# A change to a kernel

A Trainium2 kernel in raw Bass. Each change is traced through the code before it is run; then its result is given, and at the end why.

## The inputs

From the reference program:

~~~python
kernel_name = 'mk_xattn_ffn_d2_seqx_r4_4afe63'
~~~

The reference program's inputs, by name, type and shape:

~~~text
x: float32 [16, 128, 512]
ctx_1024: float32 [16, 128, 256]
fside_BxSx2_0: float32 [16, 128, 2]
L0_xattn_Wq: float32 [512, 2048]
L0_xattn_Wk: float32 [256, 2048]
L0_xattn_Wv: float32 [256, 2048]
L0_xattn_Wo: float32 [2048, 512]
L0_xattn_gq: float32 [128]
L0_xattn_gk: float32 [128]
L0_ffn_W1: float32 [1024, 512]
L0_ffn_b1: float32 [1024]
L0_ffn_W2: float32 [1024, 1024]
L0_ffn_b2: float32 [1024]
L0_ffn_W3: float32 [512, 1024]
L0_ffn_b3: float32 [512]
L1_xattn_Wq: float32 [512, 512]
L1_xattn_Wkv: float32 [256, 1024]
L1_xattn_Wout: float32 [512, 512]
L1_xattn_bout: float32 [512]
L1_ffn_W_q: float32 [512, 128]
L1_ffn_keys: float32 [2, 64, 64]
L1_ffn_down_embed: float32 [1024, 512]
L1_ffn_up_embed: float32 [1024, 512]
L1_ffn_gate_w: float32 [512, 2048]
L1_ffn_up_w: float32 [512, 2048]
L1_ffn_down_w: float32 [2048, 512]
~~~

## The kernel

This version passes the check below. Parts that the changes do not touch are left out, as marked.

~~~python
from contextlib import ExitStack
import concourse.bass as bass
from concourse import mybir
ALU = mybir.AluOpType
ACT = mybir.ActivationFunctionType
AX = mybir.AxisListType
F32 = mybir.dt.float32
F32R = mybir.dt.float32r
I32 = mybir.dt.int32
U32 = mybir.dt.uint32
P = 128
T = 2048
NB = 16
DM = 512
KD = DM // P
# ... lines 16 to 21 left out
def spots_of(start, text):
    words = text.split()
    out, at = {}, int(1024 * start)
    for name, kb in zip(words[::2], words[1::2]):
        out[name] = at
        at += int(1024 * float(kb))
    return out
# ... lines 29 to 31 left out
def product(pe, out, pairs, first=True, last=True):
    terms = [t for a, b in pairs for t in part_products(a, b)]
    for n, (st, mv) in enumerate(terms):
        mm = pe.matmul(out, st, mv, start=first and n == 0, stop=last and n == len(terms) - 1)
    return mm
def rsqrt_steps(dve, then, out, v, t_a):
    then(dve.tensor_scalar(out.bitcast(I32), v.bitcast(I32), -0.5, float(RSQRT_MAGIC), ALU.mult, ALU.add))
    for n in range(3):
        then(dve.tensor_tensor(t_a, out, out, ALU.mult))
        then(dve.scalar_tensor_tensor(t_a, t_a, -0.5, v, ALU.mult, ALU.mult))
        last = dve.scalar_tensor_tensor(out, t_a, 1.5, out, ALU.add, ALU.mult)
# ... lines 43 to 45 left out
def norm_statistics(dve, then, tiles, x, bn, mv, ln, ln_t):
    for b in range(tiles.start, tiles.stop):
        stats = dve.bn_stats(bn[:, b, :], x[:, b, :])
    then(stats)
    for b in range(tiles.start, tiles.stop):
        stats = dve.bn_aggr(mv[:, b, :], bn[:, b, :])
    then(stats)
# ... lines 53 to 59 stand in the diff
    PIECES_OF_X = (slice(0, 1), slice(1, 2), slice(2, 4), slice(4, 8), slice(8, 12), slice(12, NB))
    spots = spots_of(0, """wq0_hi 8 wq0_lo 8 wq1_hi 8 wq1_lo 8 wk0_hi 4 wk0_lo 4 wk1_hi 4 wk1_lo 4 wv0_hi 4 wv0_lo 4
# ... lines 62 to 68 stand in the diff
        return place(name, shape, dtype, spots[name])
    def parts(name, shape):
        return sb(name + "_hi", shape, F32R), sb(name + "_lo", shape, F32R)
    wqp = [parts(f"wq{g}", [P, KD, G * D]) for g in range(2)]
    wkp = [parts(f"wk{g}", [P, KC, G * D]) for g in range(2)]
    wvp = [parts(f"wv{g}", [P, KC, G * D]) for g in range(2)]
    wop = [parts(f"wo{g}", [P, G, DM]) for g in range(2)]
    stage = [sb(f"stage{i}", [P, 2048], F32) for i in range(3)]
    xres = sb("xres", [P, NB, DM], F32)
    x_in = sb("x_in", [P, DM], F32)
    xn = sb("xn", [P, DM], F32)
    xTp = parts("xT", [P, KD, P])
# ... lines 81 to 88 left out
    prob = [sb(f"prob{g}", [P, G, P], F32) for g in range(2)]
    pT_sb = [sb(f"pT_sb{g}", [P, G * P], F32) for g in range(2)]
# ... lines 91 to 99 stand in the diff
    constants = sb("constants", [P, 3, 2 * G], F32)
# ... lines 101 to 107 stand in the diff
        mixed oT_hi oT_lo""".split()]
    PIECES = ("wq0", "wq1", "wk0", "wk1", "wv0", "wv1", "wo0", "wo1")
    names += [f"{n}_{what}" for n in PIECES for what in ("hi", "cut")]
    S = {n: sem("a_" + n) for n in names}
    def at(n, s):
        return S[n], s + 1
    def there(s):
        return not isinstance(s, int) or 0 <= s < STEPS
    def flat(w):
        return w[:].rearrange("p k w -> p (k w)")
    HOME = {"wq": wqp, "wk": wkp, "wv": wvp, "wo": wop}
    DONE_BY = {"wq0": "q_made0", "wq1": "q_made1", "wk0": "k_made0", "wk1": "k_made1", "wv0": "v_made0", "wv1": "v_made1",
                "wo0": "y_begun", "wo1": "y_ready"}
    def later_tiles(first):
        return xres[:].rearrange("p b d -> p (b d)")[:, first * DM:(first + 4) * DM]
    LANDS = ({"wq0": stage[0][:], "wk": stage[1][:], "wv": stage[2][:], "wq1": later_tiles(4), "wo0": later_tiles(8),
# ... lines 124 to 137 left out
    def split_hi(act, n, h):
# ... lines 139 to 141 left out
        act.activation(home(n, 0), staged(n, h), ACT.Copy).then_inc(S[f"{n}_hi"], 1)
    def split_lo(engine, n, h):
        engine.wait_ge(S[f"{n}_hi"], h + 1)
        engine.tensor_tensor(home(n, 1), staged(n, h), home(n, 0), ALU.subtract).then_inc(S[f"{n}_cut"], 1)
# ... lines 146 to 149 left out
    def all_steps(engine, step, **in_first_half):
        for s in range(FIRST, LOOP0):
            step(s, **in_first_half)
        with engine.Fori(LOOP0, END0) as s:
            step(s, **in_first_half)
        for s in range(END0, LOOP1):
            step(s)
        with engine.Fori(LOOP1, END1) as s:
            step(s)
        for s in range(END1, LAST):
            step(s)
    def sync(sp, ahead):
        x_tiles = x.rearrange("(b p) d -> p b d", p=P)
# ... lines 163 to 173 stand in the diff
            row = sp.snap(((s + NB) % NB) * P)
            sp.dma_start(ctx_in[:], ctxT[:, :, bass.ds(row, P)]).then_inc(S["ctx_loaded"], 16)
        def store(s):
            row, col = sp.snap((s - NB) * P), sp.snap((s - NB) * DM)
            sp.wait_ge(S["y_added"], s + 1)
            sp.dma_start(x1[bass.ds(row, P), :], xres[:].rearrange("p b d -> p (b d)")[:, bass.ds(col, DM)]).then_inc(S["stored"], 16)
        def step(s, second_half=True, storing=True):
            now = s if isinstance(s, int) else None
            if now == FIRST:
                load_res(0)
                load_ctx(0)
                sp.dma_start(ident[:], ident_in).then_inc(S["ident_loaded"], 16)
                load_res(1)
# ... lines 187 to 194 stand in the diff
                store(s - 1)
            if now is not None and AHEAD_FROM <= now < STEPS - 1:
# ... lines 197 to 202 stand in the diff
                    load_res(i)
        for s in range(FIRST, LOOP0):
            step(s, second_half=False, storing=False)
# ... lines 206 to 212 stand in the diff
            step(s)
    def gpsimd(pool, ahead):
        def fetch(n, h, after=()):
            q, k, v, o = (w[h].rearrange("(k p) w -> p k w", p=P) for w in (wq, wk, wv, wo))
            src = {"wq0": q[:, :, 0:G * D], "wq1": q[:, :, G * D:W], "wv": v, "wk": k, "wo0": o[:, 0:G], "wo1": o[:, G:2 * G]}[n]
# ... lines 218 to 220 left out
        def split_ctx(s):
            pool.wait_ge(*at("ctx_hi", s))
            pool.tensor_tensor(ctxp[1][:], ctx_in[:], ctxp[0][:], ALU.subtract).then_inc(S["ctx_split"], 1)
# ... lines 224 to 230 left out
        def root(s):
            pool.wait_ge(*at("stats_ready", s))
            pool.tensor_tensor(ln_t[:], mv[:, 1:2], constants[:, 2, 0:1], ALU.add).then_inc(S["ln_eps"], 1)
            pool.wait_ge(*at("ln_eps", s))
            pool.tensor_tensor(mv[:, 1:2], ln_t[:], constants[:, 1, 0:1], ALU.pow).then_inc(S["ln_ready"], 1)
        def step(s, roots=False):
            now = s if isinstance(s, int) else None
            if now == FIRST:
                for n in ("wq0", "wk", "wq1", "wv", "wo0", "wo1"):
                    fetch(n, 0)
                for i, value in enumerate((D * EPS, -0.5, EPS)):
                    pool.memset(constants[:, i, :], value).then_inc(S["set"], 1)
                pool.wait_ge(S["set"], 3)
                root(0)
                split_ctx(0)
                root(1)
            if there(s):
                means(s, 0)
            if now is not None and AHEAD_FROM < now < STEPS:
                ahead["gpsimd"](pool, now)
            if now == NB - 1:
                split_lo(pool, "wq0", 1)
                fetch("wq1", 1, after=[("wq0", 2)])
                split_lo(pool, "wv0", 1)
            if there(s):
                means(s, 1)
            if now != FIRST and there(s + 1):
                split_ctx(s + 1)
            if roots and now != FIRST:
                root(s + 2)
            if now == 0:
                fetch("wq0", 1, after=[("wq0", 1)])
                fetch("wv", 1, after=[("wk0", 1), ("wk1", 1)])
                fetch("wk", 1, after=[("wv0", 1), ("wv1", 1)])
            if now == NB - 1:
                fetch("wo0", 1, after=[("wk0", 2), ("wk1", 2)])
                fetch("wo1", 1, after=[("wq1", 2)])
        all_steps(pool, step, roots=True)
    def tensor(pe, ahead):
        def turn(out_bank, src, what):
            for j in range(4):
                t = pe.transpose(bank[out_bank][:, j * P:(j + 1) * P], src[:, j * P:(j + 1) * P], ident[:])
            t.then_inc(S[what], 1)
        def turn_x(s):
            if isinstance(s, int) and s == 0:
                pe.wait_ge(S["ident_loaded"], 16)
            pe.wait_ge(*at("xn_ready", s))
# ... lines 278 to 283 stand in the diff
            product(pe, bank[(7, 3)[g]][:], pairs).then_inc(S[f"q_made{g}"], 1)
        def keys(s, g):
            if isinstance(s, int) and s == 0 and g == 0:
                pe.wait_ge(*at("ctx_split", 0))
            new_weights(pe, s, f"wk{g}")
            pairs = [((ctxp[0][:, k, :], ctxp[1][:, k, :]), (wkp[g][0][:, k, :], wkp[g][1][:, k, :])) for k in range(KC)]
            product(pe, bank[(4, 5)[g]][:], pairs).then_inc(S[f"k_made{g}"], 1)
        def values(s, g):
            if g == 0:
                pe.wait_ge(*at("ctx_split", s))
# ... lines 294 to 297 left out
            new_weights(pe, s, f"wv{g}")
# ... lines 299 to 321 left out
        def turn_p(s, g):
# ... lines 323 to 325 left out
            turn((0, 3)[g], flat(prob[g]), f"p_turned{g}")
# ... lines 327 to 334 left out
        def output(s, g):
            pe.wait_ge(*at(f"oT_lo{g}", s))
            new_weights(pe, s, f"wo{g}")
# ... lines 338 to 348 stand in the diff
                if now == STEPS:
                    ahead["hidden1"](pe, 0, 2)
# ... lines 351 to 390 left out
                ahead["turn_x"](pe, 0, 1)
            if there(s):
# ... lines 393 to 405 stand in the diff
                act.wait_ge(*at("v_made1", s - 1))
            act.activation(ctxp[0][:], ctx_in[:], ACT.Copy).then_inc(S["ctx_hi"], 1)
# ... lines 408 to 418 left out
        def copy_v(s, g):
            act.wait_ge(*at(f"v_made{g}", s))
            act.activation(v_sb[g][:], bank[(6, 3)[g]][:], ACT.Copy).then_inc(S[f"v_copied{g}"], 1)
        def copy_qT(s, g):
            act.wait_ge(*at(f"q_turned{g}", s))
            act.activation(qT_sb[g][:], bank[(1, 0)[g]][:], ACT.Copy).then_inc(S[f"qT_copied{g}"], 1)
# ... lines 425 to 429 left out
                                   accum_out=den[g][:, 0, j:j + 1])
            a.then_inc(S[f"exped{g}"], 1)
# ... lines 432 to 438 stand in the diff
            if there(s) and now != 0:
                copy_v(s, 0)
# ... lines 441 to 462 left out
                split_hi(act, "wv0", 1)
            if now == FIRST:
# ... lines 465 to 471 stand in the diff
            if there(s):
                square_q(s, 1)
# ... lines 474 to 497 left out
            if now == STEPS - 2:
                ahead["split_x_hi"](act, 0, 1)
# ... lines 500 to 506 stand in the diff
            chain[0] = chain[0] + 1
            ins.then_inc(S["s_turn"], 1)
            dve.wait_ge(S["s_turn"], chain[0])
        def statistics(s):
            if isinstance(s, int):
                for i in {0: (0,), 1: (1,), 2: (2,), 4: (3, 4, 5)}.get(s, ()):
                    dve.wait_ge(S[f"xres_loaded{i}"], 16)
            if isinstance(s, int) and s == 1:
# ... lines 515 to 537 stand in the diff
        def norm_k(s, g):
            dve.wait_ge(*at(f"rms_ready{g}", s))
            dve.tensor_tensor(k_sb[g][:].rearrange("p (h d) -> p h d", h=G),
                              bank[(4, 5)[g]][:].rearrange("p (h d) -> p h d", h=G),
                              rms[g][:, 0, G:2 * G].unsqueeze(2).to_broadcast([P, G, D]), ALU.mult
                              ).then_inc(S[f"k_normed{g}"], 1)
        def copy_kT(s, g):
            dve.wait_ge(*at(f"k_turned{g}", s))
            dve.tensor_scalar(kT_sb[g][:], bank[(6, 1)[g]][:], gqk[:, 2:3], None, ALU.mult).then_inc(S[f"kT_copied{g}"], 1)
        def maxima(s, g):
# ... lines 548 to 550 left out
            dve.scalar_tensor_tensor(mx[g][:, 1, :], mx[g][:, 0, :], -1.0, rms[g][:, 0, 0:G], ALU.mult, ALU.mult
                                     ).then_inc(S[f"bias_ready{g}"], 1)
        def normalise(s, g):
            dve.wait_ge(*at(f"exped{g}", s))
            then(dve.reciprocal(den[g][:, 1, :], den[g][:, 0, :]))
            dve.tensor_tensor(prob[g][:], prob[g][:], den[g][:, 1, :].unsqueeze(2).to_broadcast([P, G, P]),
                              ALU.mult).then_inc(S[f"normed{g}"], 1)
# ... lines 558 to 560 left out
        def split_o(s, g):
            dve.wait_ge(*at(f"oT_hi{g}", s))
            dve.tensor_tensor(flat(oTp[g][1]), bank[(0, 6)[g]][:], flat(oTp[g][0]), ALU.subtract).then_inc(S[f"oT_lo{g}"], 1)
        def add_y(s):
            dve.wait_ge(*at("y_ready", s))
            r = xres[:].rearrange("p b d -> p (b d)")[:, bass.ds((s % NB) * DM, DM)]
            dve.tensor_tensor(r, r, bank[0][:], ALU.add).then_inc(S["y_added"], 1)
        def step(s, first_half=False):
            now = s if isinstance(s, int) else None
            dve.sem_clear(S["s_turn"])
            chain[0] = 0
            if there(s - 1):
# ... lines 573 to 580 stand in the diff
                split_lo(dve, "wv0", 0)
                split_lo(dve, "wv1", 0)
# ... lines 583 to 610 left out
            if now == STEPS - 1:
                ahead["layer_norm"](dve, 0, 2)
# ... lines 613 to 622 left out
            if now == STEPS - 1:
                ahead["split_x_lo"](dve, 0, 2)
                ahead["layer_norm"](dve, 0, 3)
# ... lines 626 to 632 stand in the diff
            if there(s):
                copy_kT(s, 0)
# ... lines 635 to 652 left out
            if now == FIRST:
                dve.wait_ge(S["g_loaded"], 32)
# ... lines 655 to 660 left out
        all_steps(dve, step, first_half=True)
    return S, {"sync": sync, "gpsimd": gpsimd, "tensor": tensor, "scalar": scalar, "vector": vector}
def l0_ffn(place, sem, bank, ident, A, x1, w1, b1, w2, b2, w3, b3, x2):
    HID = 1024
    KH = HID // P
    CH = 512
    NC, TPC = T // CH, CH // P
# ... lines 668 to 670 left out
    spots = spots_of(0, "xT_hi 8 xT_lo 8 h1_hi 16 h1_lo 16 " + " ".join(f"w2{n}_hi 4 w2{n}_lo 4" for n in range(6))
# ... lines 672 to 674 left out
    def sb(name, shape, dtype):
        return place("f_" + name, shape, dtype, spots[name])
# ... lines 677 to 682 left out
    x_in = [sb(f"x_in{i}", [P, DM], F32) for i in range(2)]
    res = [sb(f"res{i}", [P, DM], F32) for i in range(2)]
    xTp = parts("xT", [P, KD, CH])
# ... lines 686 to 690 left out
    bn = sb("bn", [P, 6], F32)
    mv = sb("mv", [P, 2, 2], F32)
# ... lines 693 to 697 left out
    S = {n: sem("f_" + n) for n in names}
# ... lines 699 to 726 left out
    def split_hi(act, i):
# ... lines 728 to 730 left out
        act.activation(home(i, 0), raw(i), ACT.Copy).then_inc(S["w_hi"], 1)
    def split_lo(pool, i):
        pool.wait_ge(S["w_hi"], i + 1)
        pool.tensor_tensor(home(i, 1), raw(i), home(i, 0), ALU.subtract).then_inc(S["w_cut"], 1)
    def load_x(sp, c, j):
        row = sp.snap((c * TPC + j) * P)
        if not (isinstance(c, int) and c == 0 and j < 2):
            sp.wait_ge(S["xT_turned"], tile_of(c, j) - 2)
        sp.dma_start(x_in[j % 2][:], x1[bass.ds(row, P), :]).then_inc(S[f"x_loaded{j % 2}"], 16)
# ... lines 740 to 745 left out
    def loads_ahead(sp, s):
        if s == AHEAD_FROM:
            sp.wait_ge(A["stored"], 16 * 8)
            fetch(sp, 0)
            fetch(sp, 1)
        if s == AHEAD_FROM + 3:
            sp.wait_ge(A["stored"], 16 * 11)
# ... lines 753 to 761 left out
    def sync(sp, ahead):
        def load_res(c, j, first=False, last=False):
            row = sp.snap((c * TPC + j) * P)
            if last and j >= 2:
                sp.wait_ge(S["xT_turned"], tile_of(c, j))
            elif not (first and j < 2):
                sp.wait_ge(S[f"stored{j % 2}"], 16 * (2 * c + j // 2))
            there, _ = kept_there(c, j, last)
            sp.dma_start(kept_in(j, last)[:], x1[bass.ds(row, P), :]).then_inc(there, 16)
        def store(c, j, last=False):
            row = sp.snap((c * TPC + j) * P)
            sp.wait_ge(S["y_added"], tile_of(c, j))
            sp.dma_start(x2[bass.ds(row, P), :], kept_in(j, last)[:]).then_inc(S[f"stored{j % 2}"], 16)
        def step(c, first=False):
            load_res(c, 0, first)
            load_res(c, 1, first)
            for j in range(TPC):
                load_x(sp, c + 1, j)
            for j in range(TPC):
                store(c, j)
                if j + 2 < TPC:
                    load_res(c, j + 2, first)
        sp.wait_ge(A["stored"], 16 * NB)
        sp.dma_start(b3r[:], b3).then_inc(S["b3_loaded"], 16)
        step(0, first=True)
# ... lines 787 to 795 left out
        for i in range(2):
            sp.wait_ge(S[f"stored{i}"], 16 * 2 * NC)
    def root(pool, c, j):
        pool.wait_ge(S["stats_ready"], tile_of(c, j))
        pool.tensor_tensor(rooted[:, j % 2:j % 2 + 1], mv[:, j % 2, 1:2], constants[:, 0:1], ALU.add).then_inc(S["eps_added"], 1)
        pool.wait_ge(S["eps_added"], tile_of(c, j))
        pool.tensor_tensor(mv[:, j % 2, 1:2], rooted[:, j % 2:j % 2 + 1], constants[:, 1:2], ALU.pow).then_inc(S["ln_ready"], 1)
    def gpsimd_ahead(pool, s):
        if s == AHEAD_FROM + 1:
            pool.memset(constants[:, 0:1], EPS).then_inc(S["set"], 1)
            pool.memset(constants[:, 1:2], -0.5).then_inc(S["set"], 1)
# ... lines 807 to 810 left out
        if s == 2 * NB - 4:
            pool.wait_ge(S["set"], 2)
# ... lines 813 to 823 left out
        def step(c, first=False, last=False):
            if not first:
                add_bias(c - 1, 2)
                add_bias(c - 1, 3)
            add_bias(c, 0, last)
            add_bias(c, 1, last)
            if not last and not first:
                for j in range(TPC):
                    root(pool, c + 1, j)
# ... lines 833 to 840 left out
        step(0, first=True)
# ... lines 842 to 848 left out
    def turn_x(pe, c, j):
        pe.wait_ge(S["xn_ready"], tile_of(c, j))
        if not (isinstance(c, int) and c == 0 and j < 2):
            pe.wait_ge(S["xT_lo"], tile_of(c, j) - 2)
        for k in range(KD):
            t = pe.transpose(tile_bank(c, j)[:, k * P:(k + 1) * P], x_in[j % 2][:, k * P:(k + 1) * P], ident[:])
        t.then_inc(S["xT_turned"], 1)
    def hidden1(pe, c, m):
# ... lines 857 to 859 left out
        if m == 0:
            pe.wait_ge(S["xT_lo"], tile_of(c, TPC - 1))
# ... lines 862 to 890 left out
        def step(c, first=False, last=False):
            for m in range(BEGUN if first else 0, KH):
                hidden1(pe, c, m)
            for m in range(KH):
                hidden2(c, m, first)
                if m > 0:
                    output(c, m - 1, first)
                if not last and m in (2, 6):
                    turn_x(pe, c + 1, m // 2 - 1)
                    turn_x(pe, c + 1, m // 2)
                if last:
                    ahead["tensor"](pe, m)
            output(c, KH - 1, first)
        step(0, first=True)
# ... lines 905 to 907 left out
    def split_x_hi(act, c, j):
        act.wait_ge(S["xT_turned"], tile_of(c, j))
        out = xTp[0][:, :, j * P:(j + 1) * P]
        act.activation(out, tile_bank(c, j).rearrange("p (k t) -> p k t", k=KD), ACT.Copy).then_inc(S["xT_hi"], 1)
    def hidden_hi(act, c, layer, m):
        if isinstance(c, int) and c == 0 and m == 0:
            if layer == 0:
                act.wait_ge(S["b12_loaded"], 32)
            else:
                act.wait_ge(A["stored"], 16 * NB)
# ... lines 918 to 925 left out
        def step(c, first=False, last=False):
            for m in range(4 if first else 0, KH):
                hidden_hi(act, c, 0, m)
                if first:
                    for i in SLOTS.get((0, m), ()):
                        split_hi(act, i)
                if last:
                    ahead["scalar"](act, 0, m)
            for m in range(KH):
                hidden_hi(act, c, 1, m)
                if first:
                    for i in SLOTS.get((1, m), ()):
                        split_hi(act, i)
                if last:
                    ahead["scalar"](act, 1, m)
                if not last and m in (2, 6):
                    split_x_hi(act, c + 1, m // 2 - 1)
                    split_x_hi(act, c + 1, m // 2)
        step(0, first=True)
# ... lines 945 to 948 left out
    def statistics(dve, c, j):
        dve.wait_ge(S[f"x_loaded{j % 2}"], 16 * (2 * c + j // 2 + 1))
        if not (isinstance(c, int) and c == 0 and j == 0):
            dve.wait_ge(S["stats_ready"], tile_of(c, j) - 1)
        dve.bn_stats(bn[:], x_in[j % 2][:]).then_inc(S["s_turn"], 1)
        chain[0] = chain[0] + 1
        dve.wait_ge(S["s_turn"], chain[0])
        dve.bn_aggr(mv[:, j % 2, :], bn[:]).then_inc(S["stats_ready"], 1)
    def layer_norm(dve, c, j):
        dve.wait_ge(S["ln_ready"], tile_of(c, j))
        dve.tensor_scalar(x_in[j % 2][:], x_in[j % 2][:], mv[:, j % 2, 0:1], mv[:, j % 2, 1:2], ALU.subtract, ALU.mult
                          ).then_inc(S["xn_ready"], 1)
    def split_x_lo(dve, c, j):
        dve.wait_ge(S["xT_hi"], tile_of(c, j))
        hi, lo = (p[:, :, j * P:(j + 1) * P] for p in xTp)
        dve.tensor_tensor(lo, tile_bank(c, j).rearrange("p (k t) -> p k t", k=KD), hi, ALU.subtract).then_inc(S["xT_lo"], 1)
    def hidden_lo(dve, c, layer, m):
# ... lines 966 to 972 left out
        dve.tensor_tensor(lo, relu[m % 2][:], hi, ALU.subtract).then_inc(S["h_lo"], 1)
# ... lines 974 to 978 left out
        def step(c, first=False, last=False):
            dve.sem_clear(S["s_turn"])
            chain[0] = 0
            for m in range(5 if first else 0, KH):
                hidden_lo(dve, c, 0, m)
                if not first and 2 <= m < 2 + TPC:
                    add_y(c - 1, m - 2)
                if last:
                    ahead["vector"](dve, 0, m)
            for m in range(KH):
                if not last and m in (0, 4):
                    statistics(dve, c + 1, m // 2)
                    statistics(dve, c + 1, m // 2 + 1)
                if not last and m in (1, 5):
                    layer_norm(dve, c + 1, m // 2)
                    layer_norm(dve, c + 1, m // 2 + 1)
                hidden_lo(dve, c, 1, m)
                if not last and m in (2, 6):
                    split_x_lo(dve, c + 1, m // 2 - 1)
                    split_x_lo(dve, c + 1, m // 2)
                if last:
                    ahead["vector"](dve, 1, m)
        step(0, first=True)
# ... lines 1002 to 1022 left out
def l1_attention(place, sem, bank, score_banks, ident, over, x2, ctxT, pos, wq, wkv, wo, bo, wr, keys_in, x3):
# ... lines 1024 to 1028 left out
    spots = spots_of(0, """xn 2 xT_hi 2 xT_lo 2 ctx_in 1 ctx_hi 1 ctx_lo 1 qk0 2 qk1 2 rotA0 2 sin2 1 qkT0 4 qkT1 4 v 4 wo_hi 8 wo_lo 8
# ... lines 1030 to 1035 left out
    def sb(name, shape, dtype):
        return place("l_" + name, shape, dtype, spots[name])
# ... lines 1038 to 1041 left out
    xn, bor = (sb(n, [P, DM], F32) for n in ("xn", "bo"))
    x_all = sb("x_all", [P, NB, DM], F32)
    xTp = parts("xT", [P, KD, P])
# ... lines 1045 to 1062 left out
    bn, mv = sb("bn", [P, 6], F32), sb("mv", [P, 2], F32)
    ln_t = sb("ln_t", [P, 1], F32)
# ... lines 1065 to 1082 left out
    S = {n: sem("l_" + n) for n in loads + ["cleared"] + names}
# ... lines 1084 to 1086 left out
    def at(n, s):
        return S[n], s + 1
    def there(s):
        return not isinstance(s, int) or 0 <= s < NB
# ... lines 1091 to 1093 left out
    def all_steps(engine, step):
        for s in range(EVEN):
            step(s)
        with engine.Fori(EVEN, UNEVEN) as s:
            step(s)
        for s in range(UNEVEN, NB):
            step(s)
    def load_x(sp, i):
        tiles = TILES[i]
        sp.dma_start(x_all[:, tiles, :], x2.rearrange("(b p) d -> p b d", p=P)[:, tiles, :]).then_inc(S[f"x_loaded{i}"], 16)
    def load_ctx(sp, s):
        if not (isinstance(s, int) and s == 0):
            sp.wait_ge(*at("ctx_lo", s - 1))
        row = sp.snap(s * P)
        sp.dma_start(ctx_in[:], ctxT[:, :, bass.ds(row, P)]).then_inc(S["ctx_loaded"], 16)
    def load_weights(sp, n):
        if n > 0:
            sp.wait_ge(S["w_cut"], n)
        sp.dma_start(stage[:], (wq, wkv, wo)[n].rearrange("(k p) w -> p k w", p=P)).then_inc(S["w_staged"], 16)
# ... lines 1113 to 1131 left out
    def sync(sp, ahead):
        def store(s):
            row = sp.snap(s * P)
            sp.wait_ge(*at("y_added", s))
            sp.dma_start(x3[bass.ds(row, P), :], x_of(s)).then_inc(S["stored"], 16)
        def step(s):
            if there(s + 2):
                load_ctx(sp, s + 2)
            if there(s - 1):
                store(s - 1)
            if isinstance(s, int) and s == NB - 3:
                sp.wait_ge(*at("q_made", NB - 1))
                ahead["first_load"](sp)
# ... lines 1145 to 1151 left out
        pool.tensor_tensor(ln_t[:], mv[:, 1:2], constants[:, 0:1], ALU.add).then_inc(S["ln_eps"], 1)
        pool.wait_ge(*at("ln_eps", s))
        pool.tensor_tensor(mv[:, 1:2], ln_t[:], constants[:, 1:2], ALU.pow).then_inc(S["ln_ready"], 1)
# ... lines 1155 to 1205 left out
        def step(s):
            if there(s + 1):
                split_ctx(pool, s + 1)
            if there(s + 1) and not (isinstance(s, int) and s == 0):
                by_cosine(pool, s + 1, 0)
            if there(s - 1):
                split_o(pool, s - 1)
            if there(s + 1):
                by_cosine(pool, s + 1, 1)
            if there(s + 2):
                add_bias(pool, s + 2)
            if there(s + 4):
                root(pool, s + 4)
            if there(s - 1):
                root_y(pool, s - 1)
            if isinstance(s, int) and s == 0:
                cut_wo()
            if isinstance(s, int) and s == UNEVEN + 1:
                cut_wr()
# ... lines 1225 to 1394 left out
        def step(s):
            if there(s + 1) and not (isinstance(s, int) and s == 0):
                keys(pe, s + 1)
            if there(s):
                turn_m(pe, s, 1)
                score_shifted(pe, s, 0)
            if there(s - 1):
                output(pe, s - 1)
            if there(s + 1):
                turn_q(pe, s + 1, 0)
            if turned_here(s - 2):
                turn_y(pe, s - 2)
            if isinstance(s, int) and s == NB - 1:
                turn_y(pe, SHORT)
            if there(s):
                score_shifted(pe, s, 1)
            if isinstance(s, int) and s == NB - 1:
                turn_y(pe, SHORT + 1)
                route_queries(pe, 0)
            if there(s + 1):
                turn_k(pe, s + 1, 0)
            no_queries = isinstance(s, int) and s == NB - 2
            if there(s + 2):
                queries(pe, s + 2)
            if no_queries:
                turn_q(pe, s + 1, 1)
                turn_k(pe, s + 1, 1)
            if there(s + 1):
                score(pe, s + 1, 0)
                if not no_queries:
                    turn_k(pe, s + 1, 1)
            if there(s):
                sum_up(pe, s)
            if there(s + 1):
                if not no_queries:
                    turn_q(pe, s + 1, 1)
                values(pe, s + 1)
                turn_m(pe, s + 1, 0)
                score(pe, s + 1, 1)
            if there(s):
                mix(pe, s)
            if there(s + 3):
                turn_x(pe, s + 3)
# ... lines 1438 to 1460 left out
    def ctx_hi(act, s):
# ... lines 1462 to 1538 left out
        def step(s):
            if there(s - 1):
                o_hi(act, s - 1)
            if isinstance(s, int) and s == NB - 1:
                act.wait_ge(*at("v_made", NB - 1))
                ahead["scalar"](act, 0)
            if there(s + 1) and not (isinstance(s, int) and s == 0):
                copy_qk(act, s + 1, 1)
            if there(s):
                exps(act, s, 0)
                maxima_in(act, s, 1)
            if there(s + 1):
                turned_in(act, s + 1, 0, 0)
            if turned_here(s - 2):
                y_hi(act, s - 2)
            if isinstance(s, int) and s == NB - 1:
                y_hi(act, SHORT)
            if there(s):
                exps(act, s, 1)
            if isinstance(s, int) and s == NB - 1:
                y_hi(act, SHORT + 1)
            if there(s + 1):
                turned_in(act, s + 1, 1, 0)
                turned_in(act, s + 1, 1, 1)
            if there(s + 2):
                copy_qk(act, s + 2, 0)
            if there(s + 1):
                turned_in(act, s + 1, 0, 1)
                maxima_in(act, s + 1, 0)
            if there(s + 2):
                ctx_hi(act, s + 2)
            if there(s + 1):
                copy_v(act, s + 1)
            if there(s + 3):
                x_hi(act, s + 3)
            if isinstance(s, int) and s == UNEVEN:
                cut_wr()
# ... lines 1576 to 1595 left out
    def then(dve, ins):
        chain[0] = chain[0] + 1
        ins.then_inc(S["s_turn"], 1)
        dve.wait_ge(S["s_turn"], chain[0])
# ... lines 1600 to 1608 left out
        for part in TWO_PI:
# ... lines 1610 to 1631 left out
    def layer_norm(dve, s):
        if there(s - 1):
            dve.wait_ge(*at("xT_turned", s - 1))
        dve.wait_ge(*at("ln_ready", s))
        dve.tensor_scalar(xn[:], x_of(s), mv[:, 0:1], mv[:, 1:2], ALU.subtract, ALU.mult).then_inc(S["xn_ready"], 1)
# ... lines 1637 to 1641 left out
    def x_lo(dve, s):
        dve.wait_ge(*at("xT_hi", s))
        hi, lo = (p[:].rearrange("p k t -> p (k t)") for p in xTp)
        dve.tensor_tensor(lo, bank[x_bank(s)][:], hi, ALU.subtract).then_inc(S["xT_lo"], 1)
# ... lines 1646 to 1667 left out
    def normalise(dve, s):
# ... lines 1669 to 1672 left out
        dve.tensor_tensor(o_sb[:], bank[7][:], rden[:], ALU.mult).then_inc(S["o_ready"], 1)
# ... lines 1674 to 1686 left out
    def layer_norm_y(dve, t):
        before = t - 2 if isinstance(t, int) and t > SHORT else t - 1
# ... lines 1689 to 1691 left out
        dve.tensor_scalar(yn_of(t)[:], x_of(t), mv_y[:, 0:1], mv_y[:, 1:2], ALU.subtract, ALU.mult).then_inc(S["yn_ready"], 1)
# ... lines 1693 to 1804 left out
INTER, J, CH = 2048, 2, 512
PAIRS, NC, TPC = INTER // (J * P), T // CH, CH // P
W = J * P
NG, ND = KD * W, J * DM
def l1_mlp_experts(place, sem, bank, before, x3, table, gate, up, down, iota, out):
    TOP, NE, SLOTS, PER = 8, 1024, 6, 2
# ... lines 1811 to 1814 left out
    spots = spots_of(96, "stage 12 up0 4 hi0 12 gate0 4") | spots_of(28, "down0 4 down1 4 prod1_hi 2 prod1_lo 2 x_in0 2 x_in1 2")
# ... lines 1816 to 1819 left out
    def sb(name, shape, dtype):
        return place("m_" + name, shape, dtype, spots[name])
# ... lines 1822 to 1826 left out
    x_in = [sb(f"x_in{i}", [P, DM], F32) for i in range(2)]
# ... lines 1828 to 1831 left out
    where = sb("place", [P, 4, 2, TOP], U32)
# ... lines 1833 to 1835 left out
    which = sb("which", [P, 4, TOP], U32)
# ... lines 1837 to 1840 left out
    row = sb("row", [P, NB, TOP], U32)
# ... lines 1842 to 1847 left out
    y, ln, r = before["y"], before["ln"], before["r"]
# ... lines 1849 to 1851 left out
    S = {n: sem("m_" + n) for n in names}
# ... lines 1853 to 1882 left out
    def sync(sp):
        def load_x(t):
            if t >= 2:
                sp.wait_ge(S["dotted"], (t - 1) * TOP // PER)
            sp.dma_start(x_in[t % 2][:], x3[t * P:(t + 1) * P, :]).then_inc(S[f"x_loaded{t % 2}"], 16)
        load_weights(sp, 1)
        sp.wait_ge(S["stored"], 16 * NB)
# ... lines 1890 to 1899 left out
        for t in range(NB):
            sp.wait_ge(S["y_added"], TPC * (PAIRS - 1) * NC + t + 1)
            sp.wait_ge(S["spent"], (t + 1) * TOP // PER)
            sp.dma_start(out[t * P:(t + 1) * P, :], y[:, t, :]).then_inc(S["stored"], 16)
        sp.wait_ge(S["stored"], 2 * 16 * NB)
# ... lines 1905 to 1932 left out
        def step(n, c, slot, previous):
            gate_and_up(pe, n, c, slot, 0)
            down(n - 1, previous, J - 1)
            gate_and_up(pe, n, c, slot, 1)
            down(n, slot, 0)
# ... lines 1938 to 1954 left out
    def cut_first(act, part):
        cols = slice(2 * NG * part, 2 * NG + ND * part)
        act.wait_ge(S["w_staged"], 48)
        act.activation(hi[0][:, cols], stage[:, cols], ACT.Copy).then_inc(S["w_hi"], 1)
    def gates(act, n, j):
# ... lines 1960 to 1964 left out
        act.activation(prodp[j][0][:], gated[j][:], ACT.Copy).then_inc(S["prod_hi"], 1)
# ... lines 1966 to 1970 left out
    def scalar(act):
        def cut(pair):
# ... lines 1973 to 1975 left out
            act.activation(hi[pair % 2][:], stage[:], ACT.Copy).then_inc(S["w_hi"], 1)
# ... lines 1977 to 2013 left out
    def multiply(dve, n, j):
        dve.wait_ge(S["silu_ready"], J * n + j + 1)
        dve.wait_ge(S["up_made"], J * n + j + 1)
        dve.tensor_tensor(gated[j][:], gated[j][:], bank[2 * j + 1][:], ALU.mult).then_inc(S["prod_ready"], 1)
        dve.wait_ge(S["prod_hi"], J * n + j + 1)
        dve.tensor_tensor(prodp[j][1][:], gated[j][:], prodp[j][0][:], ALU.subtract).then_inc(S["prod_lo"], 1)
    def cut_lo(dve, pair, i):
        dve.wait_ge(S["w_hi"], pair + 2 if pair or i == 2 else 1)
        third = slice(i * NG, (i + 1) * NG)
        dve.tensor_tensor(lo[pair % 2][i][:], stage[:, third], hi[pair % 2][:, third], ALU.subtract).then_inc(S["w_cut"], 1)
# ... lines 2024 to 2033 left out
    def vector(dve):
        chain = [0]
        def then(ins):
            chain[0] = chain[0] + 1
            ins.then_inc(S["s_turn"], 1)
            dve.wait_ge(S["s_turn"], chain[0])
# ... lines 2040 to 2083 left out
        def dots(g):
            t = tile_of(g)
            dve.wait_ge(S[f"x_loaded{t % 2}"], 16 * (t // 2 + 1))
# ... lines 2087 to 2109 left out
        for n in range(STEPS):
            dve.sem_clear(S["s_turn"])
            chain[0] = 0
            for j in range(J):
                if n:
                    multiply(dve, n, j)
                if j == 0 and n:
                    if n == 1:
                        dve.wait_ge(S["stored"], 16 * NB)
# ... lines 2119 to 2143 left out
    return out
def build(nc, a, out):
# ... lines 2146 to 2151 stand in the diff
            stage_sems.append(nc.alloc_semaphore(name=name))
            return stage_sems[-1]
# ... lines 2154 to 2158 left out
        bank = [four_banks[:, 512 * i:512 * (i + 1)] for i in range(4)]
        bank += [top.enter_context(nc.psum_tensor(f"bank{i}", [P, 512], F32))[:] for i in range(4, 8)]
        ident = top.enter_context(nc.sbuf_tensor("ident", [P, P], F32))
        base = nc.sbuf_base
# ... lines 2163 to 2169 stand in the diff
        for s in free:
            nc.release_semaphore(s)
            stage_sems.remove(s)
        known, ahead2, programs2 = l1_attention(place, sem, bank, four_banks[:], ident, over, x2, a["ctxT"], a["pos"], a["wq1"], a["wkv"],
                                         a["wo1"], a["bo"], a["wr"], a["keys"], x3)
        ahead3, programs3 = l1_mlp_experts(place, sem, bank, known, x3, a["table"], a["gate"], a["up"], a["down"], a["iota"], out)
# ... lines 2176 to 2249 left out
~~~

## The check

Each version is built for the chip and then run in the instruction-level simulator with its race detector on. The run must end, and the outputs must be finite and agree with the reference within bounds. A version can fail by a data race, a semaphore race, a deadlock, NaN or inf, wrong values, a read of memory that it has not written, or a refusal by the build. The simulator fills memory that was never written with NaN and refuses most reads of bytes that still belong to an earlier tile.

## Change 1, to the kernel above

~~~diff
--- before.py
+++ after.py
@@ -53,7 +53,7 @@
     dve.tensor_copy(ln[:, tiles, 0], mv[:, tiles, 0])
     then(dve.tensor_scalar(ln_t[:, 0, tiles], mv[:, tiles, 1], EPS, None, ALU.add))
     then(rsqrt_steps(dve, then, ln[:, tiles, 1], ln_t[:, 0, tiles], ln_t[:, 1, tiles]))
-def l0_attention(place, sem, bank, ident, ident_in, x, ctxT, wq, wk, wv, wo, gq, gk, x1):
+def l0_attention(place, sem, bank, ident, ident_in, x, ctxT, wq, wk, wv, wo, gq, gk, kept_xT, x1):
     H, D, HALF, G = 16, 128, 8, 4
     W = HALF * D
     STEPS = 2 * NB
@@ -62,7 +62,7 @@
         wv1_hi 4 wv1_lo 4 wo0_hi 8 wo0_lo 8 wo1_hi 8 wo1_lo 8 stage0 8 stage1 8 stage2 8 xres 32 x_in 2 xn 2 xT_hi 2 xT_lo 2
         ctx_in 1 ctx_hi 1 ctx_lo 1 k_sb0 2 k_sb1 2 v_sb0 2 v_sb1 2 qT_sb0 2 qT_sb1 2 kT_sb0 2 kT_sb1 2 junk0 2 junk1 2
         prob0 2 prob1 2 pT_sb0 2 pT_sb1 2 oT0_hi 2 oT0_lo 2 oT1_hi 2 oT1_lo 2""")
-    spots |= spots_of(199, """bn .03125 mv .03125 ln .125 ln_t .03125 ln_now .03125 gqk .03125 ssq0 .03125 ssq1 .03125 rms0 .09375
+    spots |= spots_of(199, """bn .03125 mv .03125 ln_t .03125 gqk .03125 ssq0 .03125 ssq1 .03125 rms0 .09375
         rms1 .09375 constants .09375 mx0 .03125 mx1 .03125 den0 .03125 den1 .03125""")
     spots |= spots_of(200, "q_sb0 2 q_sb1 2")
     def sb(name, shape, dtype):
@@ -91,9 +91,7 @@
     oTp = [parts(f"oT{g}", [P, G, P]) for g in range(2)]
     bn = sb("bn", [P, 6], F32)
     mv = sb("mv", [P, 2], F32)
-    ln = sb("ln", [P, NB, 2], F32)
     ln_t = sb("ln_t", [P, 1], F32)
-    ln_now = sb("ln_now", [P, 2], F32)
     gqk = sb("gqk", [P, 3], F32)
     ssq = [sb(f"ssq{g}", [P, 2, G], F32) for g in range(2)]
     rms = [sb(f"rms{g}", [P, 3, 2 * G], F32) for g in range(2)]
@@ -101,7 +99,7 @@
     mx = [sb(f"mx{g}", [P, 2, G], F32) for g in range(2)]
     den = [sb(f"den{g}", [P, 2, G], F32) for g in range(2)]
     names = """ident_loaded x_loaded ctx_loaded xres_loaded0 xres_loaded1 xres_loaded2 xres_loaded3 xres_loaded4 xres_loaded5
-        g_loaded stats_ready ln_eps ln_ready xn_ready xT_turned xT_hi xT_lo ctx_hi ctx_split set eps_added0 eps_added1 stored
+        g_loaded xT_stored stats_ready ln_eps ln_ready xn_ready xT_turned xT_hi xT_lo ctx_hi ctx_split set eps_added0 eps_added1 stored
         s_turn y_begun y_ready y_added wq0_staged wv_staged wk_staged wq1_staged wo0_staged wo1_staged""".split()
     names += [f"{n}{g}" for g in range(2) for n in """q_made k_made v_made q_copied v_copied q_squared k_squared
         rms_ready k_normed q_turned k_turned qT_copied kT_copied scored bias_ready exped normed p_turned pT_copied
@@ -163,11 +161,18 @@
         def load_res(i):
             tiles = PIECES_OF_X[i]
             sp.dma_start(xres[:, tiles, :], x_tiles[:, tiles, :]).then_inc(S[f"xres_loaded{i}"], 16)
-        def load_x(s):
-            row = sp.snap((s - NB) * P)
+        def store_xT(s):
+            sp.wait_ge(*at("xT_hi", s))
+            sp.wait_ge(*at("xT_lo", s))
+            for part in range(2):
+                sp.dma_start(kept_xT[part][bass.ds(sp.snap(s * P), P), :], flat(xTp[part]).bitcast(F32)).then_inc(S["xT_stored"], 16)
+        def load_xT(s):
             if not (isinstance(s, int) and s == NB):
-                sp.wait_ge(*at("xn_ready", s - 1))
-            sp.dma_start(x_in[:], x[bass.ds(row, P), :]).then_inc(S["x_loaded"], 16)
+                sp.wait_ge(*at("xT_hi", s - 1))
+                sp.wait_ge(*at("xT_lo", s - 1))
+            for part in range(2):
+                row = sp.snap((s - NB) * P)
+                sp.dma_start((x_in, xn)[part][:], kept_xT[part][bass.ds(row, P), :]).then_inc(S["x_loaded"], 16)
         def load_ctx(s):
             if there(s - 1):
                 sp.wait_ge(*at("ctx_split", s - 1))
@@ -187,8 +192,12 @@
                 sp.dma_start(gqk[:, 0:1], gq).then_inc(S["g_loaded"], 16)
                 sp.dma_start(gqk[:, 1:2], gk).then_inc(S["g_loaded"], 16)
                 load_res(2)
-            if second_half and there(s + 2):
-                load_x(s + 2)
+            if now == NB - 1:
+                sp.wait_ge(S["xT_stored"], 32 * NB)
+                sp.wait_ge(*at("xT_turned", NB - 1))
+                load_xT(NB)
+            if second_half and there(s + 1) and now != NB - 1:
+                load_xT(s + 1)
             if now == STEPS - 1:
                 ahead["loads"](sp, now)
             if storing:
@@ -197,6 +206,8 @@
                 ahead["loads"](sp, now)
             if there(s + 2):
                 load_ctx(s + 2)
+            if not second_half and there(s + 1) and now != NB - 1:
+                store_xT(s + 1)
             if now == 0:
                 for i, n in ((3, "wq1"), (4, "wo0"), (5, "wo1")):
                     sp.wait_ge(S[f"{n}_cut"], 1)
@@ -206,7 +217,7 @@
         with sp.Fori(LOOP0, END0) as s:
             step(s, second_half=False, storing=False)
         for s in range(END0, LOOP1):
-            step(s, storing=s > NB)
+            step(s, second_half=s >= NB, storing=s > NB)
         with sp.Fori(LOOP1, END1) as s:
             step(s)
         for s in range(END1, LAST):
@@ -278,6 +289,7 @@
             turn(2, xn, "xT_turned")
         def queries(s, g):
             if g == 0:
+                pe.wait_ge(*at("xT_hi", s))
                 pe.wait_ge(*at("xT_lo", s))
             new_weights(pe, s, f"wq{g}")
             pairs = [((xTp[0][:, k, :], xTp[1][:, k, :]), (wqp[g][0][:, k, :], wqp[g][1][:, k, :])) for k in range(KD)]
@@ -338,11 +350,11 @@
             pairs = [((oTp[g][0][:, j, :], oTp[g][1][:, j, :]), (wop[g][0][:, j, :], wop[g][1][:, j, :])) for j in range(G)]
             mm = product(pe, bank[0][:], pairs, first=g == 0, last=g == 1)
             mm.then_inc(S[("y_begun", "y_ready")[g]], 1)
-        def step(s):
+        def step(s, first_half=False):
             now = s if isinstance(s, int) else None
             if there(s):
                 keys(s, 0)
-            if there(s + 1):
+            if there(s + 1) and (first_half or now == NB - 2):
                 turn_x(s + 1)
             if there(s - 1):
                 output(s - 1, 0)
@@ -393,13 +405,17 @@
                 mix(s, 0)
             if now == STEPS - 1:
                 ahead["hidden1"](pe, 0, 1)
-        all_steps(pe, step)
+        all_steps(pe, step, first_half=True)
     def scalar(act, ahead):
-        def split_xT(s):
-            act.wait_ge(*at("xT_turned", s))
+        def split_xT(s, first_half):
+            if first_half:
+                act.wait_ge(*at("xT_turned", s))
+            else:
+                act.wait_ge(S["x_loaded"], 32 * (s - NB + 1))
             if there(s - 1):
                 act.wait_ge(*at("q_made1", s - 1))
-            act.activation(flat(xTp[0]), bank[2][:], ACT.Copy).then_inc(S["xT_hi"], 1)
+                act.wait_ge(S["xT_stored"], 32 * s if first_half else 32 * NB)
+            act.activation(flat(xTp[0]), bank[2][:] if first_half else x_in[:], ACT.Copy).then_inc(S["xT_hi"], 1)
         def split_ctx(s):
             act.wait_ge(S["ctx_loaded"], 16 * (s + 1))
             if there(s - 1):
@@ -432,7 +448,7 @@
         def split_o(s, g):
             act.wait_ge(*at(f"mixed{g}", s))
             act.activation(flat(oTp[g][0]), bank[(0, 6)[g]][:], ACT.Copy).then_inc(S[f"oT_hi{g}"], 1)
-        def step(s):
+        def step(s, first_half=False):
             now = s if isinstance(s, int) else None
             if there(s - 1):
                 split_o(s - 1, 0)
@@ -465,7 +481,7 @@
                 split_ctx(0)
                 split_hi(act, "wq0", 0)
             if there(s + 1):
-                split_xT(s + 1)
+                split_xT(s + 1, first_half or now == NB - 2)
             if now == FIRST:
                 for n in ("wk0", "wk1", "wq1", "wv0", "wv1"):
                     split_hi(act, n, 0)
@@ -500,7 +516,7 @@
             if now == STEPS - 1:
                 ahead["hidden_hi"](act, 0, 0, 0)
                 ahead["split_hi"](act, 5)
-        all_steps(act, step)
+        all_steps(act, step, first_half=True)
     def vector(dve, ahead):
         chain = [0]
         def then(ins):
@@ -515,23 +531,20 @@
                 dve.wait_ge(*at("xn_ready", 0))
             then(dve.bn_stats(bn[:], xres[:].rearrange("p b d -> p (b d)")[:, bass.ds(s * DM, DM)]))
             dve.bn_aggr(mv[:], bn[:]).then_inc(S["stats_ready"], 1)
-        def layer_norm(s, first_half):
+        def layer_norm(s):
             if there(s - 1):
                 dve.wait_ge(*at("xT_turned", s - 1))
-            kept = ln[:].rearrange("p b c -> p (b c)")[:, bass.ds((s % NB) * 2, 2)]
+            dve.wait_ge(*at("ln_ready", s))
+            dve.tensor_scalar(xn[:], xres[:].rearrange("p b d -> p (b d)")[:, bass.ds(s * DM, DM)], mv[:, 0:1], mv[:, 1:2],
+                              ALU.subtract, ALU.mult).then_inc(S["xn_ready"], 1)
+        def split_xT(s, first_half):
             if first_half:
-                dve.wait_ge(*at("ln_ready", s))
-                dve.tensor_copy(kept, mv[:])
-                dve.tensor_scalar(xn[:], xres[:].rearrange("p b d -> p (b d)")[:, bass.ds(s * DM, DM)], mv[:, 0:1], mv[:, 1:2],
-                                  ALU.subtract, ALU.mult).then_inc(S["xn_ready"], 1)
+                dve.wait_ge(*at("xT_hi", s))
+                dve.tensor_tensor(flat(xTp[1]), bank[2][:], flat(xTp[0]), ALU.subtract).then_inc(S["xT_lo"], 1)
             else:
-                dve.wait_ge(S["x_loaded"], 16 * (s - NB + 1))
-                then(dve.tensor_copy(ln_now[:], kept))
-                dve.tensor_scalar(xn[:], x_in[:], ln_now[:, 0:1], ln_now[:, 1:2], ALU.subtract, ALU.mult
-                                  ).then_inc(S["xn_ready"], 1)
-        def split_xT(s):
-            dve.wait_ge(*at("xT_hi", s))
-            dve.tensor_tensor(flat(xTp[1]), bank[2][:], flat(xTp[0]), ALU.subtract).then_inc(S["xT_lo"], 1)
+                dve.wait_ge(S["x_loaded"], 32 * (s - NB + 1))
+                dve.wait_ge(*at("q_made1", s - 1))
+                dve.tensor_copy(flat(xTp[1]), xn[:]).then_inc(S["xT_lo"], 1)
         def copy_q(s, g):
             dve.wait_ge(*at(f"q_made{g}", s))
             dve.tensor_copy(q_sb[g][:], bank[(7, 3)[g]][:]).then_inc(S[f"q_copied{g}"], 1)
@@ -573,8 +586,8 @@
                 maxima(s - 1, 1)
             if now == FIRST:
                 statistics(0)
-            if there(s + 1):
-                layer_norm(s + 1, first_half or now == NB - 2)
+            if there(s + 1) and (first_half or now == NB - 2):
+                layer_norm(s + 1)
             if now == FIRST:
                 statistics(1)
             if now == 0:
@@ -626,7 +639,7 @@
             if now == FIRST:
                 split_lo(dve, "wq0", 0)
             if there(s + 1):
-                split_xT(s + 1)
+                split_xT(s + 1, first_half or now == NB - 2)
             if now == FIRST:
                 for n in ("wk0", "wk1", "wq1"):
                     split_lo(dve, n, 0)
@@ -2146,6 +2159,7 @@
     x1 = nc.dram_tensor("x1", (T, DM), F32).ap()
     x2 = nc.dram_tensor("x2", (T, DM), F32).ap()
     x3 = nc.dram_tensor("x3", (T, DM), F32).ap()
+    kept_xT = nc.dram_tensor("kept_xT", (2, T, DM), F32).ap()
     with ExitStack() as top:
         stage_sems = []
         def sem(name):
@@ -2163,7 +2177,7 @@
         def place(name, shape, dtype, spot):
             return nc.alloc_sbuf_tensor_at(name, shape, dtype, offset=base + spot)
         done, programs0 = l0_attention(place, sem, bank, ident, a["ident"], a["x"], a["ctxT"], a["wq0"], a["wk0"], a["wv0"], a["wo0"],
-                                       a["gq"], a["gk"], x1)
+                                       a["gq"], a["gk"], kept_xT, x1)
         over, ahead1, programs1 = l0_ffn(place, sem, bank, ident, done, x1, a["w1"], a["b1"], a["w2"], a["b2"], a["w3"], a["b3"], x2)
         free = [s for n, s in done.items() if not n.rstrip("012345").endswith(("loaded", "staged", "stored"))]
         over["semaphores"] = ranges_of([s.num for s in free])
~~~

### Trace

1. Hunks in order, without judgement.
 - Signature: gains `kept_xT`.
 - Spots at 199 KiB and tiles: `ln`, `ln_now` go.
 - Names: `xT_stored` is added.
 - sync: `load_x` is replaced by `store_xT` (xTp hi/lo to DRAM, 2×16 on `xT_stored`) and `load_xT` (DRAM to `x_in` and `xn`, 2×16 on `x_loaded`). The step places them and changes `second_half` to `s >= NB`.
 - tensor: `queries` also waits `xT_hi`; `turn_x` (bank 2) runs in the first half only.
 - scalar: `split_xT` copies bank 2 or `x_in` into `xTp[0]`, with new waits.
 - vector: `layer_norm` is first half only, without the kept copies; `split_xT` subtracts from bank 2, or copies `xn` into `xTp[1]`.
 - build: DRAM tensor `kept_xT` (2, 2048, 512) F32 is made and passed.

2. Which steps count as first half? `root(s + 2)` runs only under the in-first-half flag, and the old `layer_norm(s + 1, first_half or now == NB - 2)` fits END0 = 14. Under that reading `layer_norm`, `turn_x` and both `split_xT` halves take the first branch for step −1 (tile 0) through step 14 (tile 15). From step 15 (tile 16) they take the second branch. All three engines use the same expression, `first_half or now == NB - 2`, so they agree tile by tile. `xn_ready` and `xT_turned` stop at 16.

3. Does sync match that? `not second_half and there(s + 1) and now != NB - 1` stores tiles 0 to 15 in steps −1 to 14. At step 15, `second_half` is false (15 >= 16 fails), the store is excluded, and the special block issues `load_xT(16)`. At step 16, `second_half` is true and `load_xT(17)` runs; the last is `load_xT(31)` at step 30, since `there(32)` is false. Every tile is stored once and loaded once.

4. DRAM contents. Tile t is written at rows 128t of each part. For s = 16, `row = (s - NB) * P` is 0; for s = 31 it is 1920. The load is behind `sp.wait_ge(S["xT_stored"], 32 * NB)`, which is 512, the full count of 32 DMAs. The Trainium skill says only the full increment means data has landed, and here no partial value is tested. A wait of 512 also appears elsewhere in the kernel (`2 * 16 * NB`). Read-after-write in DRAM is ordered.

5. Shapes and types. `flat(xTp[part]).bitcast(F32)` is [128, 512] F32, and each `kept_xT` slice is [128, 512] F32, so no cast is asked of the SP queue, which the Trainium skill leaves to SWDGE. On return `x_in` and `xn` are F32 [128, 512]. Scalar copies `x_in` into F32R, and Vector's `tensor_copy` writes F32R from SBUF. Both values were already written as F32R once, so a second rounding leaves them alone. Layout inside the row is (k w) both ways. The values equal the first-half `xTp`, provided that x normalises identically in both halves: the old second half used the same x and the kept statistics, so it does.

6. Can `xTp[0]` be overwritten while its store reads it? Tile 1: scalar waits `q_made1` ≥ 1 and `xT_stored` ≥ 32·1, the two DMAs of tile 0. Store 1 cannot add to the count earlier, because it waits `xT_hi` ≥ 2, which this very activation gives. So 32·s cannot be met by a mixture. Tile 15 waits for 480, tile 16 for 512. For `xTp[1]` in the first half, Vector waits `xT_hi` of the same tile, which scalar gave after that wait. In the second half, for tile 16, Vector waits `x_loaded` ≥ 32, from a DMA that SP issued after 512 was seen. Closed for both parts.

7. Does the PE's reading of `xTp` hold? `queries(s, 0)` waits `xT_hi` and `xT_lo`. The added wait is needed, since second-half `xT_lo` no longer follows `xT_hi`. For overwrites, scalar waits `q_made1` of s − 1, and Vector waits it too in the second half and follows it through `xT_hi` in the first; matmuls complete in program order per the Trainium skill, so the increment on the last product of g = 1 covers g = 0. Closed by `dve.wait_ge(*at("q_made1", s - 1))`.

8. `x_in` and `xn` in the second half. `load_xT(16)` writes `xn`: its last reader is the PE's transpose of tile 15, covered by `xT_turned` ≥ 16, and its last Vector write precedes that. `x_in` has no earlier user in the printed lines. `load_xT(17)` waits `xT_hi` ≥ 17 and `xT_lo` ≥ 17, scalar's read of `x_in` and Vector's read of `xn` for tile 16. Both readers first waited `x_loaded` ≥ 32, so the next pair cannot add to a count still awaited. Tile 31 waits 32·16 = 512. No semaphore race appears.

9. Does SP's new blocking close a cycle? Step −1: `load_ctx(1)` waits `ctx_split(0)`, then `store_xT(0)` waits `xT_lo(0)`, a product of Vector's step −1; its xres, ident and g loads were all issued before. Step 0: `store_xT(1)` delays `load_res(3..5)`, needed by `statistics(4)`. With `statistics(0)` and `statistics(1)` in step −1, that belongs to a later step than `xT_lo(1)`, so nothing returns. Middle step 7: SP waits `ctx_split(8)` then `xT_lo(8)`, both of step 7; scalar's step 8 needs `store_xT(8)`. The chain goes forward.

10. Second half, step 20: `load_xT(21)` waits `xT_hi` and `xT_lo` of tile 20, made in step 19, and precedes `store(19)` and `load_ctx(22)`. Consumers run in step 20. What could hold SP earlier is step 19's `store(18)`, its context load and possibly `ahead["loads"]`. The context load for the next step already sits after `ahead["loads"]`, so almost the same slack existed. The remaining lines of `loads_ahead` are left out, so its last waits cannot be followed.

11. Removed pieces. `then(tensor_copy(ln_now...))` leaves with its own `s_turn` increment, and `chain` is local to the step, so counts stay consistent after `sem_clear`. `kept` was only read by the removed branch. `layer_norm` now reads `mv` directly behind `ln_ready`, exactly the scalar operands already used in the first half. Without `turn_x`, bank 2 is unused by this path in the second half; the last reader is `xT_lo(15)`, and the PE's `queries(15)` waits for it. Whether left-out lines of the FFN wait on `A["xn_ready"]` or `A["xT_turned"]` above 16 is not visible; the printed ones use `A["stored"]`.

12. Release of semaphores: `xT_stored` ends in "stored", so `free` excludes it, like its neighbours `g_loaded` and the other loads. One more semaphore stays held; the total of live ones cannot be formed from the printed lines. The small tiles at 199 KiB shrink, so no space question arises.

13. Nothing printed fails. The riskiest new access is the DMA into `xn` and `x_in` over buffers still being consumed; it closes with `sp.wait_ge(*at("xT_turned", NB - 1))` for tile 16 and the paired `xT_hi`/`xT_lo` waits afterwards. The rewriting of `xTp` under its store closes with the `xT_stored` wait. Residual risk is a left-out wait on a count that now stops at 16, which would hang. The forecast is a pass.

Verdict before the run: it passes the check (chance of passing: 83 in 100).

### Result

The version passed the check. It also gave the right result on a Trainium2 chip.

## Why change 1 passed

A near version failed with a data race:

~~~text
RaceCondition: Single-core race (core 0)
READ(xT_hi_71) without proper synchronization with prior op WRITE(xT_hi_71) which is Activation instruction #507, but this READ is only synchronized with Activation instructions through #501.
Prior Instruction I-9016 : ACT Activation wait:S[a_xT_stored]>=512 out=[dt.float32r@xT_hi_71_set:[[512, 128], [1, 512]]] in=[dt.float32@x_in_69_set:[[512, 128], [1, 512]], 0, 1, 0] func=ActivationFunctionType.Copy  update:S[a_xT_hi]++1
[cut]
~~~

From that version to this one:

~~~diff
--- before.py
+++ after.py
@@ -290,4 +290,5 @@
         def queries(s, g):
             if g == 0:
+                pe.wait_ge(*at("xT_hi", s))
                 pe.wait_ge(*at("xT_lo", s))
             new_weights(pe, s, f"wq{g}")
~~~

The change could most easily have broken at the PE's read of `xTp[0]` in the second half. In the first half Vector's `split_xT` waits `dve.wait_ge(*at("xT_hi", s))` before it gives `xT_lo`, so a PE wait on `xT_lo` also covered Scalar's write of the hi part. In the second half Vector waits only `x_loaded` and `q_made1`, then copies `xn` into `xTp[1]`. Its `xT_lo` says nothing of the Scalar activation from `x_in`. The added `pe.wait_ge(*at("xT_hi", s))` in `queries` restores that order.

The near version lacks only this line. Its message names a read of `xT_hi_71` not ordered behind Activation #507, whose input is `x_in_69_set` and whose wait is `a_xT_stored` at 512, which is `32 * NB`: Scalar's second-half copy. The cut message does not name the reader; it is likely the PE's matmul in `queries`, the one place the added wait guards.

The deciding rule comes from the code and the message: a reader needs a wait that covers each writer, and `xT_lo` no longer implied `xT_hi`. The Trainium skill supports it, since engines run in parallel and synchronise only through semaphores.

The trace in hindsight. Step 7 decided it: it says the added wait "is needed, since second-half `xT_lo` no longer follows `xT_hi`", which the near version's race confirms. Step 13 ranked another access, the DMA into `xn` and `x_in`, as riskiest.



Step 2 took END0 = 14 from a reading of the old condition, as the loop constants are left out. Steps 10 and 11 left open the FFN's unseen waits, on SP loads and on counts that stop at 16; the pass settles that none of them hangs.

To carry over. When a change gives one of two producers a new source, so that its semaphore no longer follows the other producer's, check that each consumer waits on both semaphores.
